# A change to a kernel

A Trainium2 kernel in raw Bass. Each change is traced through the code before it is run; then its result is given, and at the end why.

## The kernel

This version passes the check below. Parts that the changes do not touch are left out, as marked.

~~~python
from contextlib import ExitStack
import numpy as np
import concourse.bass as bass
from concourse import mybir
ALU = mybir.AluOpType
ACT = mybir.ActivationFunctionType
AX = mybir.AxisListType
F32 = mybir.dt.float32
BF16 = mybir.dt.bfloat16
F16 = mybir.dt.float16
I32 = mybir.dt.int32
U32 = mybir.dt.uint32
U8 = mybir.dt.uint8
P = 128
B, T, D = 32, 128, 128
S = 77
NT = B * T // P
# ... lines 18 to 20 left out
def cnt(value):
    return max(value, 0) if isinstance(value, int) else value
def span(n, size):
    return bass.ds(n * size, size)
# ... lines 25 to 27 left out
        self.two = self.v % 2
def pipeline(eng, units, lag, unroll, step):
    first, full = -(-(lag + unroll) // unroll), units // unroll
    def straight(t):
        step(lambda k: Unit(0, t - k, unroll) if 0 <= t - k < units else None)
    for t in range(first * unroll):
        straight(t)
    with eng.Fori(first, full) as i:
        for u in range(unroll):
            step(lambda k, u=u: Unit(i, u - k, unroll))
    for t in range(full * unroll, units + lag):
        straight(t)
# ... lines 40 to 52 left out
    def sb(self, name, shape, dtype=F32):
        return self.ctx.enter_context(self.nc.sbuf_tensor(f"{self.prefix}_{name}", shape, dtype))
# ... lines 55 to 107 left out
def rstd_block(nc, g, name, rms=False):
    with ExitStack() as ctx:
        m = Memory(nc, ctx, name)
        a, b = m.sb("a", [P, NT]), m.sb("b", [P, NT])
        shifted, rooted = m.sem("shifted"), m.sem("rooted")
# ... lines 113 to 118 left out
        def _(dve):
            ch = Chain(dve, shifted)
# ... lines 121 to 131 left out
            if rms:
# ... lines 133 to 139 left out
        def _(act):
            act.wait_ge(shifted, STEPS)
            act.activation(b[:, :], a[:, :], ACT.Sqrt).then_inc(rooted, 1)
            if rms:
                act.wait_ge(shifted, STEPS + 4)
# ... lines 145 to 172 left out
def l0_scores(nc, g, io, attn, sumsq, xn_all, xT_all):
    with ExitStack() as ctx:
# ... lines 175 to 183 left out
        normed, turned, copied, scored, tenthed, leaked, squared = (
            m.sem(k) for k in ("normed", "turned", "copied", "scored", "tenthed", "leaked", "squared"))
        block = ctx.enter_context(nc.Block())
        @block.sync
        def _(sp):
            def step(at):
                if k := at(0):
                    sp.wait_ge(scored, cnt(k.n - 3))
                    sp.dma_start(ctxT[:, k.v, :], io["ctxT"][bass.ds(k.n, 1), :, :].rearrange("a p s -> p (a s)")
                                 ).then_inc(ctx_in[k.v], 16)
            pipeline(sp, NT, 0, 4, step)
        @block.vector
        def _(dve):
# ... lines 197 to 205 left out
            pipeline(dve, NT, 3, 4, step)
        @block.tensor
        def _(pe):
            def step(at):
                if k := at(0):
                    pe.wait_ge(normed, k.n * 2 + 1)
                    pe.wait_ge(copied, cnt(k.n * 2 - 2))
                    pe.transpose(pT[k.two][:, 0:T], xn[:, k.two, :], g.ident[:, :]).then_inc(turned, 1)
                if k := at(1):
# ... lines 215 to 217 left out
                    pe.matmul(pS[k.two][0:S, 0:T], ctxT[:, k.v, :], xT[:, k.two, :],
                              start=True, stop=True).then_inc(scored, 1)
            pipeline(pe, NT, 3, 4, step)
        @block.scalar
        def _(act):
            def step(at):
                if k := at(0):
                    act.wait_ge(turned, k.n + 1)
                    act.wait_ge(scored, cnt(k.n - 1))
                    act.copy(xT[:, k.two, :], pT[k.two][:, 0:T]).then_inc(copied, 1)
                    act.copy(tile_of(xT_all, k.n), pT[k.two][:, 0:T]).then_inc(copied, 1)
                if k := at(1):
                    act.wait_ge(scored, k.n + 1)
# ... lines 231 to 237 left out
            pipeline(act, NT, 3, 4, step)
def l0_norms(nc, g, sumsq, root, nine):
    with ExitStack() as ctx:
        m = Memory(nc, ctx, "a0n")
        shifted, rooted = m.sem("shifted"), m.sem("rooted")
        block = ctx.enter_context(nc.Block())
        @block.vector
        def _(dve):
            ch = Chain(dve, shifted)
# ... lines 247 to 252 left out
        def _(act):
            act.wait_ge(shifted, 1)
            act.activation(root[:, :], sumsq[:, :], ACT.Sqrt).then_inc(rooted, 1)
def l0_mix(nc, g, io, attn, nine, xn_all, xT_all):
    with ExitStack() as ctx:
# ... lines 258 to 277 left out
        def _(sp):
# ... lines 279 to 284 left out
            pipeline(sp, NT, 0, 4, step)
# ... lines 286 to 289 left out
        def _(act):
            def step(at):
                if k := at(0):
# ... lines 293 to 300 left out
                    act.copy(xT[:, k.two, :], tile_of(xT_all, k.n)).then_inc(x_copied, 1)
                if k := at(1):
                    act.wait_ge(summed, k.n + 1)
                    act.wait_ge(ctx_part, cnt(k.n - 1))
                    act.copy(numT[:, k.two, :], pN[k.two][:, 0:T]).then_inc(num_copied, 1)
# ... lines 306 to 310 left out
            pipeline(act, NT, 4, 4, step)
        @block.tensor
        def _(pe):
# ... lines 314 to 332 left out
            pipeline(pe, NT, 4, 4, step)
        @block.vector
        def _(dve):
# ... lines 336 to 360 left out
            pipeline(dve, NT, 4, 4, step)
SPIKES = 5
def l0_feed_forward(nc, g, io):
    FC = 512 // P
    with ExitStack() as ctx:
# ... lines 366 to 377 left out
        def _(dve):
# ... lines 379 to 390 left out
                    for _ in range(1, SPIKES):
                        ch.link(dve.scalar_tensor_tensor(drive[:, :], before, 1.0, yy, ALU.is_gt, ALU.subtract))
                        ch.link(dve.scalar_tensor_tensor(mem[:, :], before, 0.9, drive[:, :], ALU.mult, ALU.subtract))
                        ch.link(dve.scalar_tensor_tensor(count[:, :], mem[:, :], 1.0, count[:, :], ALU.is_gt, ALU.add))
                        before = mem[:, :]
                    add_into_x(dve, g, ch, count[:, :], fifth[:, 0:1], k.n)
                    assert ch.n == K
            pipeline(dve, NT, 4, 4, step)
        @block.tensor
        def _(pe):
            pe.wait_ge(g.weights_in["L0f"], 16 * len(g.loads["L0f"]))
            def step(at):
                if k := at(1):
                    pe.wait_ge(copied, k.n + 1)
                    pe.wait_ge(relued, cnt(k.n - 1))
                    for c in range(FC):
                        mm = pe.matmul(pH[k.two][:, c * T:(c + 1) * T], g.w_fc[:, c * P:(c + 1) * P], xT[:, k.two, :],
                                       start=True, stop=True)
                    mm.then_inc(hidden, 1)
                if k := at(0):
                    pe.wait_ge(normed, k.n + 1)
                    pe.wait_ge(copied, cnt(k.n - 1))
                    pe.transpose(pT[k.two][:, 0:T], xn[:, k.two, :], g.ident[:, :]).then_inc(turned, 1)
                if k := at(3):
                    pe.wait_ge(squared, k.n + 1)
                    pe.wait_ge(y_copied, cnt(k.n - 1))
                    for c in range(FC):
                        mm = pe.matmul(pY[k.two][:, 0:D], sq[:, k.two, c * T:(c + 1) * T], g.w_proj[:, c, :],
                                       start=(c == 0), stop=(c == FC - 1))
                    mm.then_inc(projected, 1)
            pipeline(pe, NT, 4, 4, step)
        @block.scalar
        def _(act):
            def step(at):
                if k := at(1):
                    act.wait_ge(hidden, k.n + 1)
                    act.wait_ge(squared, cnt(k.n - 1))
                    act.activation(act1[:, k.two, :], pH[k.two][:, 0:FC * T], ACT.Relu).then_inc(relued, 1)
                if k := at(0):
                    act.wait_ge(turned, k.n + 1)
                    act.wait_ge(hidden, cnt(k.n - 1))
                    act.copy(xT[:, k.two, :], pT[k.two][:, 0:T]).then_inc(copied, 1)
                if k := at(3):
                    act.wait_ge(projected, k.n + 1)
                    act.wait_ge(spiked, cnt(k.n - 1) * K)
                    act.copy(y[:, k.two, :], pY[k.two][:, 0:D]).then_inc(y_copied, 1)
            pipeline(act, NT, 4, 4, step)
        @block.gpsimd
        def _(pool):
            def step(at):
                if k := at(2):
                    pool.wait_ge(relued, k.n + 1)
                    pool.wait_ge(projected, cnt(k.n - 1))
                    pool.tensor_tensor(sq[:, k.two, :], act1[:, k.two, :], act1[:, k.two, :], ALU.mult
                                       ).then_inc(squared, 1)
            pipeline(pool, NT, 4, 4, step)
MASK_FILL = -2.3819763e38
HIGH = 3.3e38
class Heads:
    def __init__(self, name, heads, wq, wk, wv, wo, load, gate, rope=None, rms=False, bq=None, bk=None, bv=None,
                 bo=None):
        self.name, self.heads, self.width = name, heads, D // heads
        self.wq, self.wk, self.wv, self.wo = wq, wk, wv, wo
        self.load, self.gate, self.rope, self.rms = load, gate, rope, rms
        self.bq, self.bk, self.bv, self.bo = bq, bk, bv, bo
        per = 512 // S
        self.banks = [(h, min(per, heads - h)) for h in range(0, heads, per)]
        self.chunks = -(-heads * PITCH // P)
        self.groups = [range(c, min(c + 4, self.chunks)) for c in range(0, self.chunks, 4)]
        self.blocks = len(self.groups)
PITCH = 80
PERIOD = 5
FIRST_HEAD = (0, 1, 3, 4, 5)
def attention(nc, g, io, a):
    H, W = a.heads, a.width
    SB = len(a.banks)
    with ExitStack() as ctx:
        m = Memory(nc, ctx, a.name)
# ... lines 469 to 475 stand in the diff
        nmax, total, over = m.sb("nmax", [P, 2, H]), m.sb("total", [P, 2, H]), m.sb("over", [P, 2, H])
        overx, overT, oT = m.sb("overx", [P, 2, D]), m.sb("overT", [P, 2, T]), m.sb("oT", [P, 2, T])
        pF, pQ, pO = m.ps("pF"), m.ps("pQ"), m.ps("pO")
        pS = m.ps("pS", (P, SB, 512))
        pE = [m.ps(f"pE{i}") for i in range(2)]
        ctx_in = [m.sem(f"ctx_in{i}") for i in range(4)]
        (cleared, wide_bias, bias_product, bias_steps, scaled, normed, turned, x_copied, q_made, q_steps, q_turned,
         q_copied, k_made, k_copied, spread, v_taken, scored, shifted, exped, summed, spread_over, over_turned,
         over_copied, roped, ceiled, v_spread, ex_turned, ex_copied, weighted, divided, projected, added, biased, ctx_normed, ctx_turned,
         ctx_copied) = (m.sem(k) for k in (
             "cleared", "wide_bias", "bias_product", "bias_steps", "scaled", "normed", "turned", "x_copied", "q_made",
             "q_steps", "q_turned", "q_copied", "k_made", "k_copied", "spread", "v_taken", "scored",
             "shifted", "exped", "summed", "spread_over", "over_turned", "over_copied", "roped", "ceiled", "v_spread", "ex_turned", "ex_copied",
# ... lines 489 to 495 stand in the diff
        if a.bo is not None:
            bv_wide, out_bias = m.sb("bv_wide", [P, P]), m.sb("out_bias", [P, D])
        SHIFT = 3 if a.rms else 2 * SB
        QSTEPS, QREADY = {None: (1, 1), "tables": (6, 5), "positions": (1, None)}[a.rope]
        ROPE = 4
        CLEARED = 3
        KC = 2 * T
        VC = KC + 2 * S if a.rms else T
        block = ctx.enter_context(nc.Block())
        def ex_heads(two):
            return ex[:, two, 0:H * PITCH].rearrange("p (h x) -> p h x", x=PITCH)[:, :, 0:S]
        def rows_of(slot, c):
            start = c * P % PITCH
            return ctxT[:, slot, :, :].rearrange("p a x -> p (a x)")[:, start:start + P]
        @block.sync
        def _(sp):
            def step(at):
                if k := at(0):
                    if a.rms:
                        sp.wait_ge(ctx_normed, cnt(k.n - 3))
                        sp.dma_start(ctxr[:, k.v, :], tile_rows(io["ctx"], k.n)).then_inc(ctx_in[k.v], 16)
                    else:
                        sp.wait_ge(q_made, cnt(k.n - 3))
                        sp.dma_start(ctxT[:, k.v, :, 0:S], tile_rows(io["ctxT"], k.n).unsqueeze(1).broadcast_to(
                            [P, 3, S])).then_inc(ctx_in[k.v], 16)
            sp.wait_ge(cleared, CLEARED)
            pipeline(sp, NT, 0, 4, step)
        @block.gpsimd
        def _(pool):
            for t in (vS, ex, ctxT):
                pool.memset(t[:], 0.0).then_inc(cleared, 1)
            if a.bo is not None:
                pool.wait_ge(bias_steps, 2)
            def rope(k):
                ch = Chain(pool, roped, k.n * ROPE)
                pool.wait_ge(q_steps, k.n * QSTEPS + QSTEPS)
                pool.wait_ge(q_turned, cnt(k.n - 1))
                pool.wait_ge(roped, k.n * ROPE)
                q0, q2 = (v.rearrange("p (h c f) -> p h c f", c=2, f=W // 2)
                          for v in (biased_q[:, k.two, :], swapped[:, :]))
                cos, sin = tile_of(g.cos_q, k.n), tile_of(g.sin_q, k.n)
                for half in range(2):
                    ch.mark(pool.tensor_tensor(
                        q2[:, :, half, :], q0[:, :, 1 - half, :],
                        wide(sin[:, half * W // 2:(half + 1) * W // 2], H), ALU.mult))
                ch.link(pool.tensor_tensor(qrow[:, k.two, :].rearrange("p (g f) -> p g f", f=W // 2),
                                           biased_q[:, k.two, :].rearrange("p (g f) -> p g f", f=W // 2),
                                           wide(cos, 2 * H), ALU.mult))
# ... lines 544 to 550 stand in the diff
                                       over[:, e.two, :].unsqueeze(2).broadcast_to([P, H, W]),
                                       g.ones[:, 0:D].rearrange("p (h w) -> p h w", h=H), ALU.mult
                                       ).then_inc(spread_over, 1)
                    if a.bo is not None:
                        pool.wait_ge(normed, e.n + 1)
                        pool.tensor_tensor(tile_of(g.x, e.n), tile_of(g.x, e.n), out_bias[:, :], ALU.add
                                           ).then_inc(biased, 1)
# ... lines 558 to 567 stand in the diff
                    else:
                        pool.wait_ge(k_copied, k.n + 1)
                    pool.wait_ge(scored, cnt(k.n - 1) * SB)
                    pool.tensor_tensor(kS[:, k.two, :, :], wide(kT[:, k.two, :], H), heads_mask(g, a),
# ... lines 572 to 584 stand in the diff
            if a.bo is not None:
                pe.wait_ge(wide_bias, 1)
                pe.matmul(pO[:, 0:D], bv_wide[:, :], a.wo, start=True, stop=True).then_inc(bias_product, 1)
                pe.wait_ge(bias_steps, 1)
            if a.rms:
                pe.wait_ge(scaled, 3)
            def turn(k, b):
                pe.wait_ge(ex_copied, cnt(k.n * a.blocks + b - 1))
                r = (k.two * a.blocks + b) % 2
                for j, c in enumerate(a.groups[b]):
                    t = pe.transpose(pE[r][:, j * T:(j + 1) * T], ex[:, k.two, c * P:(c + 1) * P], g.ident[:, :])
                t.then_inc(ex_turned, 1)
            def weigh(k, b):
                pe.wait_ge(ex_copied, k.n * a.blocks + b + 1)
# ... lines 599 to 605 stand in the diff
                for c in range(min(a.chunks, PERIOD)):
                    if a.rms:
                        t = pe.matmul(pQ[:, VC + c * W:VC + (c + 1) * W], rows_of(k.two, c), a.wv, start=True, stop=True)
                    else:
                        wv = a.wv.rearrange("p (g x) -> p g x", g=2)[:, :, W * FIRST_HEAD[c]:W * (FIRST_HEAD[c] + 3)]
                        t = pe.matmul(pQ[:, VC + c * 6 * W:VC + (c + 1) * 6 * W], rows_of(k.v, c), wv, start=True,
                                      stop=True)
                t.then_inc(q_made, 1)
            def q_and_k(k):
                pe.wait_ge(x_copied, k.n + 1)
                pe.wait_ge(v_taken, cnt(k.n))
                if a.rms:
                    pe.matmul(pQ[:, 0:T], a.wq[:, 0:D], xT[:, k.two, :], start=True, stop=True)
                    pe.matmul(pQ[:, T:2 * T], a.wq[:, D:2 * D], xT[:, k.two, :], start=True, stop=True)
                    pe.wait_ge(ctx_normed, k.n + 1)
                    pe.transpose(pF[:, 0:S], ctxn[:, k.two, :], g.ident[0:S, 0:S]).then_inc(ctx_turned, 1)
                    pe.wait_ge(ctx_copied, k.n + 1)
                    c = ctxT[:, k.two, 0, 0:S]
                    pe.matmul(pQ[:, KC:KC + S], a.wk[:, 0:D], c, start=True, stop=True)
                    pe.matmul(pQ[:, KC + S:KC + 2 * S], a.wk[:, D:2 * D], c, start=True, stop=True)
                    make_v(k)
                    return
                pe.wait_ge(ctx_in[k.v], k.round * 16 + 16)
                pe.matmul(pF[:, 0:S], a.wk, ctxT[:, k.v, 0, 0:S], start=True, stop=True).then_inc(k_made, 1)
                if a.rope == "positions":
                    pe.matmul(pQ[:, 0:D], xT[:, k.two, :], a.wq, start=True, stop=True)
                else:
# ... lines 633 to 639 stand in the diff
                        pe.wait_ge(q_steps, c.n * QSTEPS + QREADY)
                    else:
                        pe.wait_ge(q_copied, c.n + 1)
# ... lines 643 to 655 stand in the diff
                    pe.wait_ge(exped, e.n + 1)
                    turn(e, 0)
                if k:
                    q_and_k(k)
# ... lines 660 to 687 stand in the diff
                act.wait_ge(ex_turned, e.n * a.blocks + b + 1)
                act.wait_ge(weighted, cnt(e.n * a.blocks + b - 1))
                r = (e.two * a.blocks + b) % 2
# ... lines 691 to 697 stand in the diff
                    act.copy(xT[:, k.two, :], pF[:, 0:T]).then_inc(x_copied, 1)
                if e and not a.rms:
                    copy_heads(e, 0)
                if k and a.rms:
                    act.wait_ge(ctx_turned, k.n + 1)
                    act.wait_ge(q_made, cnt(k.n - 1))
                    act.copy(ctxT[:, k.two, :, 0:S], wide(pF[:, 0:S], 3)).then_inc(ctx_copied, 1)
                elif k:
                    act.wait_ge(k_made, k.n + 1)
# ... lines 707 to 727 stand in the diff
            dve.wait_ge(g.gates_done, 1)
            dve.wait_ge(cleared, CLEARED)
            gate = g.tanh_gate[:, a.gate:a.gate + 1]
            if a.bo is not None:
                dve.tensor_scalar(bv_wide[:, :], g.ones[:, 0:P], a.bv, None, ALU.mult).then_inc(wide_bias, 1)
                dve.wait_ge(bias_product, 1)
                ch = Chain(dve, bias_steps)
# ... lines 735 to 740 stand in the diff
                ch = Chain(dve, shifted, k.n * SHIFT)
                dve.wait_ge(scored, k.n * SB + 1)
                dve.wait_ge(ex_turned, cnt(k.n - 1) * a.blocks)
                if a.rms:
# ... lines 745 to 753 stand in the diff
                    return
                for j, (h, n) in enumerate(a.banks):
                    dve.wait_ge(scored, k.n * SB + j + 1)
                    ch.mark(dve.tensor_reduce(nmax[:, k.two, h:h + n],
                                              pS[:, j, 0:n * S].rearrange("p (h s) -> p h s", h=n), AX.X, ALU.max,
                                              negate=True))
                if between:
                    between()
                for j, (h, n) in enumerate(a.banks):
                    dve.wait_ge(shifted, k.n * SHIFT + j + 1)
                    ch.mark(dve.tensor_tensor(ex_heads(k.two)[:, h:h + n, :],
                                              pS[:, j, 0:n * S].rearrange("p (h s) -> p h s", h=n),
                                              nmax[:, k.two, h:h + n].unsqueeze(2).broadcast_to([P, n, S]), ALU.add))
                assert ch.n == SHIFT
            def take_q(k):
                ch = Chain(dve, q_steps, k.n * QSTEPS)
                dve.wait_ge(q_made, k.n + 1)
                if a.rope is None:
                    dve.wait_ge(scored, cnt(k.n - 1) * SB)
                    ch.mark(dve.tensor_scalar(qT[:, k.two, :], pQ[:, 0:T], a.bq, None, ALU.add))
                elif a.rope == "tables":
                    dve.wait_ge(scored, cnt(k.n - 1))
                    r1, r2, k1, k2 = rq[:, 0, :], rq[:, 1, :], rk[:, 0, :], rk[:, 1, :]
                    ch.mark(dve.tensor_tensor(r1, pQ[:, 0:T], g.rope_q[:, 0, :], ALU.mult))
                    ch.mark(dve.tensor_tensor(r2, pQ[:, T:2 * T], g.rope_q[:, 1, :], ALU.mult))
                    ch.mark(dve.tensor_tensor(k1, pQ[:, KC:KC + S], g.rope_k[:, 0, :], ALU.mult))
                    ch.link(dve.tensor_tensor(k2, pQ[:, KC + S:KC + 2 * S], g.rope_k[:, 1, :], ALU.mult))
                    ch.mark(dve.tensor_tensor(qT[:, k.two, :], r1, r2, ALU.add))
                    dve.wait_ge(spread, cnt(k.n - 1))
                    ch.mark(dve.tensor_tensor(kT[:, k.two, :], k1, k2, ALU.add))
                else:
                    dve.wait_ge(roped, cnt(k.n - 1) * ROPE)
                    ch.mark(dve.tensor_tensor(biased_q[:, k.two, :], pQ[:, 0:D], a.bq, ALU.add))
                assert ch.n == QSTEPS
            def take_v(k):
                C = a.chunks
                if a.rms:
# ... lines 791 to 803 stand in the diff
                        dve.wait_ge(biased, o.n + 1)
                    add_into_x(dve, g, Chain(dve, added, o.n * ADD_STEPS), pO[:, 0:D], gate, o.n)
                if k:
                    dve.wait_ge(turned, cnt(k.n - 1))
                    layer_norm(dve, g, xn[:, k.two, :], k.n).then_inc(normed, 1)
                    if a.rms:
                        dve.wait_ge(ctx_in[k.v], k.round * 16 + 16)
                        dve.wait_ge(ctx_turned, cnt(k.n - 1))
                        dve.tensor_scalar(ctxn[:, k.two, :], ctxr[:, k.v, :], g.ctx_rstd[:, bass.ds(k.n, 1)], None,
                                          ALU.mult).then_inc(ctx_normed, 1)
                if e:
                    dve.wait_ge(exped, e.n + 1)
                    dve.wait_ge(spread_over, cnt(e.n - 1))
                    dve.tensor_reduce(total[:, e.two, :], ex_heads(e.two), AX.X, ALU.add).then_inc(summed, 1)
                    dve.wait_ge(summed, e.n * 2 + 1)
                    dve.reciprocal(over[:, e.two, :], total[:, e.two, :]).then_inc(summed, 1)
                if c:
                    shift(c, add_in if o else None)
                elif o:
                    add_in()
                if k:
                    take_q(k)
                    take_v(k)
                if e:
                    dve.wait_ge(weighted, e.n * a.blocks + a.blocks)
# ... lines 829 to 835 stand in the diff
    return g.head_mask[a.heads].unsqueeze(2).broadcast_to([P, a.heads, S])
def tile_rows(ap, n):
    return ap[bass.ds(n, 1), :, :].rearrange("a p s -> p (a s)")
def ctx_rms(nc, g):
    with ExitStack() as ctx:
        m = Memory(nc, ctx, "cr")
        a, b = m.sb("a", [S, NT]), m.sb("b", [S, NT])
        shifted, rooted = m.sem("shifted"), m.sem("rooted")
        block = ctx.enter_context(nc.Block())
        @block.vector
        def _(dve):
            dve.wait_ge(g.weights_in["L2a"], 16 * len(g.loads["L2a"]))
            ch = Chain(dve, shifted)
            ch.mark(dve.tensor_scalar(a[:, :], g.ctx_sum2[:, :], 1.0 / D, 1e-6, ALU.mult, ALU.add))
            ch.mark(dve.tensor_scalar(g.rms_scale[:, :], g.rms_scale[:, :], 1.0, None, ALU.add))
            dve.wait_ge(rooted, 1)
            ch.mark(dve.reciprocal(g.ctx_rstd[:, :], b[:, :]))
        @block.scalar
        def _(act):
            act.wait_ge(shifted, 1)
            act.activation(b[:, :], a[:, :], ACT.Sqrt).then_inc(rooted, 1)
ROPE_BASE = 10000.0
TWO_PI = (6.28125, 0.0019350051879882812, 3.0199159819e-07)
NEAREST = 12582912.0
HALF_PI = 1.5707963267948966
def rope_angles(nc, g):
    F = 4
    with ExitStack() as ctx:
        m = Memory(nc, ctx, "ra")
        pos = m.sb("posf", [P, NT])
        ang, turns, low = m.sb("ang", [P, NT, F]), m.sb("turns", [P, NT, F]), m.sb("low", [P, NT, F])
        steps, waved = m.sem("steps"), m.sem("waved")
        READY = 11
        block = ctx.enter_context(nc.Block())
        @block.vector
        def _(dve):
            dve.wait_ge(g.weights_in["L3a"], 16 * len(g.loads["L3a"]))
            ch = Chain(dve, steps)
            ch.link(dve.tensor_scalar(pos[:, :], g.pos[:, :], 1.0, None, ALU.mult))
            for f in range(F):
                inverse = float(np.float32(1.0) / np.float32(ROPE_BASE) ** np.float32(2 * f / (2 * F)))
                last = dve.tensor_scalar(ang[:, :, f], pos[:, :], inverse, None, ALU.mult)
                (ch.mark if f < F - 1 else ch.link)(last)
            ch.link(dve.tensor_scalar(turns[:, :, :], ang[:, :, :], 1.0 / (2 * np.pi), NEAREST, ALU.mult, ALU.add))
            ch.link(dve.tensor_scalar(turns[:, :, :], turns[:, :, :], -NEAREST, None, ALU.add))
            for part in TWO_PI:
                ch.link(dve.scalar_tensor_tensor(ang[:, :, :], turns[:, :, :], -part, ang[:, :, :], ALU.mult, ALU.add))
            ch.link(dve.tensor_scalar(ang[:, :, :], ang[:, :, :], 3.1415925, -3.1415925, ALU.min, ALU.max))
            ch.link(dve.scalar_tensor_tensor(low[:, :, :], ang[:, :, :], -1.0, ang[:, :, :], ALU.mult, ALU.min))
            ch.mark(dve.tensor_scalar(low[:, :, :], low[:, :, :], HALF_PI, None, ALU.add))
            assert ch.n == READY + 2
            dve.wait_ge(waved, 2)
            ch.mark(dve.tensor_scalar(g.sin_q[:, :, 0:F], g.sin_q[:, :, F:2 * F], -1.0, None, ALU.mult))
        @block.scalar
        def _(act):
            act.wait_ge(steps, READY + 2)
            act.activation(g.sin_q[:, :, F:2 * F], ang[:, :, :], ACT.Sin).then_inc(waved, 1)
            act.activation(g.cos_q[:, :, :], low[:, :, :], ACT.Sin).then_inc(waved, 1)
class Mixture:
    def __init__(self, name, kind, choices, tiles, row, hidden, load, gate, wg, bg, w_up, w_down, b_up=None,
                 b_down=None):
        self.name, self.kind, self.choices, self.tiles, self.row = name, kind, choices, tiles, row
        self.hidden, self.load, self.gate = hidden, load, gate
        self.wg, self.bg, self.w_up, self.w_down, self.b_up, self.b_down = wg, bg, w_up, w_down, b_up, b_down
CHOICES = 2
TOP2_TILES = -(-(CHOICES * NT + E - 1) // 4) * 4
CAPACITY = B * T // E
CHOSEN_TILES = B * T // P
NOWHERE = 60000.0
def moe_front(nc, g, mix, rows, logits):
    with ExitStack() as ctx:
        m = Memory(nc, ctx, mix.name + "f")
        xn = m.sb("xn", [P, 4, D])
        xT = m.sb("xT", [P, 2, T])
        pT, pG = ([m.ps(f"{k}{i}") for i in range(2)] for k in ("pT", "pG"))
        stored = [m.sem(f"stored{i}") for i in range(4)]
        normed, turned, copied, scored, biased = (m.sem(k) for k in ("normed", "turned", "copied", "scored", "biased"))
        block = ctx.enter_context(nc.Block())
        @block.vector
        def _(dve):
# ... lines 916 to 919 left out
            def step(at):
# ... lines 921 to 924 left out
                if k := at(2):
                    dve.wait_ge(scored, k.n + 1)
                    dve.tensor_tensor(tile_of(logits, k.n), pG[k.two][:, 0:E], mix.bg, ALU.add).then_inc(biased, 1)
            pipeline(dve, NT, 3, 4, step)
        @block.tensor
        def _(pe):
            for name in ("moe", mix.load):
                pe.wait_ge(g.weights_in[name], 16 * len(g.loads[name]))
            def step(at):
                if k := at(1):
                    pe.wait_ge(copied, k.n + 1)
                    pe.wait_ge(biased, cnt(k.n - 1))
                    pe.matmul(pG[k.two][:, 0:E], xT[:, k.two, :], mix.wg, start=True, stop=True).then_inc(scored, 1)
                if k := at(0):
                    pe.wait_ge(normed, k.n + 1)
                    pe.wait_ge(copied, cnt(k.n - 1))
                    pe.transpose(pT[k.two][:, 0:T], xn[:, k.v, :], g.ident[:, :]).then_inc(turned, 1)
            pipeline(pe, NT, 3, 4, step)
        @block.scalar
        def _(act):
            def step(at):
                if k := at(0):
                    act.wait_ge(turned, k.n + 1)
                    act.wait_ge(scored, cnt(k.n - 1))
                    act.copy(xT[:, k.two, :], pT[k.two][:, 0:T]).then_inc(copied, 1)
            pipeline(act, NT, 3, 4, step)
        @block.sync
        def _(sp):
# ... lines 953 to 956 left out
            pipeline(sp, NT, 3, 4, step)
# ... lines 958 to 963 left out
def route_top2(nc, g, mix, logits, slots, weight, tile_expert, parity):
    with ExitStack() as ctx:
# ... lines 966 to 980 left out
        def _(dve):
# ... lines 982 to 984 left out
            if mix.kind == "softmax_first":
                ch.link(dve.tensor_reduce(row[:, :], logits[:, :, :], AX.X, ALU.max, negate=True))
                ch.link(dve.tensor_tensor(sc[:, :, :], logits[:, :, :], each_expert(row[:, :]), ALU.add))
                note("shifted")
# ... lines 989 to 1009 left out
            else:
                ch.link(dve.tensor_tensor(value[1][:, :], value[1][:, :], value[0][:, :], ALU.subtract))
                note("shifted")
# ... lines 1013 to 1046 left out
        def _(act):
            act.wait_ge(steps, marks["shifted"])
# ... lines 1049 to 1056 left out
def build_index(nc, g, mix, slots, index):
    C, N = mix.choices, mix.tiles
    own = mix.kind == "experts_choose"
    reach = N // E if own else N
    with ExitStack() as ctx:
# ... lines 1062 to 1077 left out
        def _(dve):
# ... lines 1079 to 1096 left out
            pipeline(dve, NT, 0, 4, step)
# ... lines 1098 to 1100 left out
        def _(pe):
            pe.wait_ge(cleared, 1)
            pe.matmul(pI[:, 0:N], zero[:, :], zero[:, 0:N], start=True, stop=True)
            def step(at):
                k = at(0)
                pe.wait_ge(made, k.n * K + K)
                for c in range(C):
                    to = slice(c * reach, (c + 1) * reach) if own else slice(0, N)
                    mm = pe.matmul(pI[:, to], columns[:, k.two, c, :], value[:, k.two, c, :], start=False, stop=True,
                                   skip_group_check=True)
                mm.then_inc(placed, 1)
            pipeline(pe, NT, 0, 4, step)
def choose_tokens(nc, g, mix, logits, slots, weight, rows):
    H2, R2 = 2, NT // 2
    with ExitStack() as ctx:
# ... lines 1116 to 1134 left out
        def _(dve):
# ... lines 1136 to 1147 left out
            ch.link(dve.tensor_scalar(diag[:, :], g.ident[0:E, 0:E], best8[:, :], None, ALU.mult))
            product("best")
            ch.link(dve.tensor_tensor(shift[:, :, :], logits[:, :, :], each_tile(pM[:, 0:E]), ALU.subtract))
            marks["shifted"] = ch.n
# ... lines 1152 to 1219 left out
        def _(act):
            act.wait_ge(steps, marks["shifted"])
            act.activation(shift[:, :, :], shift[:, :, :], ACT.Exp).then_inc(exped, 1)
        @block.tensor
        def _(pe):
# ... lines 1225 to 1231 left out
            for h in range(H2):
                pe.transpose(pL[:, h * P:(h + 1) * P], logits[:, h * R2:(h + 1) * R2, :].rearrange("p n e -> p (n e)"),
                             g.ident[:, :])
            pe.transpose(pM[0:E, 0:P], best[:, :], g.ident[:, :]).then_inc(counted, 1)
# ... lines 1236 to 1251 left out
            for h in range(H2):
                t = pe.transpose(pL[:, h * P:(h + 1) * P], run[:, h, :], g.ident[:, :])
# ... lines 1254 to 1261 left out
def run_experts(nc, g, mix, rows, index, tile_expert, parity, results):
    N, R, FH = mix.tiles, mix.row, mix.hidden
    HC = FH // P
    gelu, chosen = mix.kind == "logits_first", mix.kind == "experts_choose"
    with ExitStack() as ctx:
# ... lines 1267 to 1281 left out
        if chosen:
            to, share, noted = m.sb("to", [P, 4], U32), m.sb("share", [P, 4]), m.sem("noted")
# ... lines 1284 to 1291 left out
        def _(pool):
# ... lines 1293 to 1296 left out
            def step(at):
# ... lines 1298 to 1311 left out
                if chosen and (k := at(7)):
# ... lines 1313 to 1319 left out
                    pool.indirect_dma_start(results, bass.IndirectOffsetOnAxis(ap=to[:, k.v:k.v + 1], axis=0),
                                            y[:, k.v, :], None, compute_op=ALU.add).then_inc(y_out[k.v], 16)
            pipeline(pool, N, 8, 4, step)
# ... lines 1323 to 1326 left out
        def _(sp):
# ... lines 1328 to 1334 left out
            pipeline(sp, N, 8, 4, step)
# ... lines 1336 to 1338 left out
        def _(pe):
            def step(at):
# ... lines 1341 to 1346 left out
                if k := at(3):
                    pe.wait_ge(xg_in[k.v], k.round * 16 + 16)
                    pe.wait_ge(x_copied, cnt(k.n - 1))
                    pe.transpose(pX[k.two][:, 0:P], xg[:, k.v, 0:D], g.ident[:, :]).then_inc(turned, 1)
                if k := at(5 + gelu):
                    pe.wait_ge(gates, k.n * GATE + GATE)
                    pe.wait_ge(h_copied, cnt(k.n - 1))
                    for c in range(HC):
                        t = pe.transpose(pH[k.two][:, c * P:(c + 1) * P], gated[:, k.two, c * P:(c + 1) * P],
                                         g.ident[:, :])
# ... lines 1357 to 1365 left out
            pipeline(pe, N, 8, 4, step)
        @block.scalar
        def _(act):
            def step(at):
                if k := at(3):
                    act.wait_ge(turned, k.n + 1)
                    act.wait_ge(upped, cnt(k.n - 1))
                    act.copy(xT[:, k.two, :], pX[k.two][:, 0:P]).then_inc(x_copied, 1)
                if k := at(5 + gelu):
                    act.wait_ge(h_turned, k.n + 1)
                    act.wait_ge(downed, cnt(k.n - 1))
                    act.copy(hT[:, k.two, :], pH[k.two][:, 0:FH]).then_inc(h_copied, 1)
# ... lines 1378 to 1386 left out
            pipeline(act, N, 8, 4, step)
        @block.vector
        def _(dve):
            def step(at):
# ... lines 1391 to 1424 left out
                if k := at(6 + gelu):
# ... lines 1426 to 1432 left out
                    elif chosen:
# ... lines 1434 to 1436 left out
                        ch.mark(dve.tensor_scalar(to[:, k.v:k.v + 1], index[:, bass.ds(k.n, 1)], 1.0, None, ALU.mult))
                    else:
                        ch.mark(dve.tensor_scalar(y[:, k.v, :], pY[k.two][:, 0:D], 1.0, None, ALU.mult))
            pipeline(dve, N, 8, 4, step)
def combine_top2(nc, g, mix, results, slots, weight):
    C = CHOICES
    with ExitStack() as ctx:
# ... lines 1444 to 1452 left out
        def _(pool):
# ... lines 1454 to 1465 left out
            pipeline(pool, NT, 3, 4, step)
        @block.vector
        def _(dve):
# ... lines 1469 to 1480 left out
            pipeline(dve, NT, 3, 4, step)
def mixture(nc, g, mix, rows, results):
    C, N = mix.choices, mix.tiles
# ... lines 1484 to 1501 left out
def build(nc, io, out):
    with ExitStack() as ctx:
# ... lines 1504 to 1511 left out
        g.ident = m.sb("ident", [P, P])
# ... lines 1513 to 1527 left out
        g.up16, g.before, g.ones16 = m.sb("up16", [P, P], F16), m.sb("before", [P, P], BF16), m.sb("ones16", [P, P], BF16)
# ... lines 1529 to 1538 left out
        g.mask8 = mask_words[:, :].bitcast(U8)
# ... lines 1540 to 1542 left out
        w = {
            "start": [(g.ident[:, :], io["ident"]), (g.gates[:, 0:4], row_bcast(io["g_xattn"])),
# ... lines 1545 to 1580 left out
        heads2 = Heads("a2", 4, w2[:, 0:2 * D], w2[:, 2 * D:4 * D], w2[:, 4 * D:4 * D + 32], w2[:, 4 * D + 32:],
                       "L2a", 2, rope="tables", rms=True)
        heads3 = Heads("a3", 16, w3[:, 0:D], w3[:, D:2 * D], w3[:, 2 * D:3 * D], w3[:, 3 * D:], "L3a", 3,
                       rope="positions", bq=b3[:, 2:2 + D], bk=b3[:, 0:1], bv=b3[:, 1:2], bo=b3[:, 2 + D:])
        blocks = [
# ... lines 1586 to 1589 left out
            lambda: (rstd_block(nc, g, "r4", rms=True), ctx_rms(nc, g), attention(nc, g, io, heads2)),
# ... lines 1591 to 1596 left out
        for b in (BLOCKS or range(8)):
            blocks[b]()
# ... lines 1599 to 1607 left out
def kernel(**inputs):
# ... lines 1609 to 1620 left out
    def rope(positions):
        angle = positions.astype(np.float32)[None, :] / timescale[part % 16][:, None]
# ... lines 1623 to 1626 left out
    def chunks(v):
        return v.reshape(E, -1, P, D).transpose(2, 0, 1, 3).reshape(P, -1)
    at = np.arange(P)
# ... lines 1630 to 1635 left out
    arrays = {
        "own": own.reshape(P, -1).astype(np.float32),
        "own_of3": np.repeat(own_of3, 8, axis=2).reshape(P, -1).astype(np.float32),
        "up1": beside(np.concatenate([a["L1_ffn_w1"], a["L1_ffn_w3"]], axis=2)), "down1": chunks(a["L1_ffn_w2"]),
        "up3": beside(np.concatenate([a["L3_ffn_W1"], a["L3_ffn_W3"]], axis=1).transpose(0, 2, 1)),
        "down3": chunks(a["L3_ffn_W2"].transpose(0, 2, 1)),
        "up2": beside(a["L2_ffn_W1"]), "down2": chunks(a["L2_ffn_W2"]),
# ... lines 1643 to 1656 left out
        "ident": np.eye(P, dtype=np.float32),
# ... lines 1658 to 1664 left out
        "rope_q": rope(np.arange(S, S + T)), "rope_k": rope(np.arange(S)),
# ... lines 1666 to 1680 left out
~~~

## The check

Each version is built for the chip and then run in the instruction-level simulator with its race detector on. The run must end, and the outputs must be finite and agree with the reference within bounds. A version can fail by a data race, a semaphore race, a deadlock, NaN or inf, wrong values, a read of memory that it has not written, or a refusal by the build. The simulator fills memory that was never written with NaN and refuses most reads of bytes that still belong to an earlier tile. The race detector takes semaphore waits and drains, with what follows from them, as order. Queue order serves between TensorE's matmuls and transposes, except in the row-tile case below; on another engine it does not order a compute instruction's write after an earlier compute instruction's read, whatever the distance. It also counts as data races, when nothing orders them, two engines on one PSUM bank and 32-partition quadrant, reads included; two matmuls from different row tiles of one tiling mode into one bank and quadrant; and two Pool instructions in which different Q7 cores both read or both write the same 16 partitions, the cores being counted from each operand's start partition. A wait on an engine's compute instruction covers its earlier compute instructions. Most reads of SBUF or PSUM bytes last written under another tensor's name are refused, padding included.

## Change 1, to the kernel above

~~~diff
--- before.py
+++ after.py
@@ -469,7 +469,7 @@
         xn, xT = m.sb("xn", [P, 2, D]), m.sb("xT", [P, 2, T])
         qT, kT = m.sb("qT", [P, 2, T]), m.sb("kT", [P, 2, S])
         kS = m.sb("kS", [P, 2, H, S])
-        vS = m.sb("vS", [P, 2, a.chunks * D])
+        vS = m.sb("vS", [P, 4, a.chunks * D])
         ctxT = m.sb("ctxT", [P, 4, 3, PITCH])
         ex = m.sb("ex", [P, 2, a.chunks * P])
         exT = m.sb("exT", [P, 2, 4 * T])
@@ -489,7 +489,7 @@
              "weighted", "divided", "projected", "added", "biased", "ctx_normed", "ctx_turned", "ctx_copied"))
         if a.rms:
             ctxr, ctxn = m.sb("ctxr", [S, 4, D]), m.sb("ctxn", [S, 2, D])
-            ceiling, v_one = m.sb("ceiling", [P, 2, S]), m.sb("v_one", [P, 2, a.chunks * W])
+            ceiling, v_one = m.sb("ceiling", [P, NT * S]), m.sb("v_one", [P, 2, a.chunks * W])
             rq, rk = m.sb("rq", [P, 2, T]), m.sb("rk", [P, 2, S])
         if a.rope == "positions":
             qrow, biased_q, swapped = m.sb("qrow", [P, 2, D]), m.sb("biased_q", [P, 2, D]), m.sb("swapped", [P, D])
@@ -544,7 +544,7 @@
                 ch.mark(pool.tensor_tensor(qrow[:, k.two, :], qrow[:, k.two, :], swapped[:, :], ALU.add))
                 assert ch.n == ROPE
             def step(at):
-                if e := at(2):
+                if e := at(3):
                     pool.wait_ge(summed, e.n * 2 + 2)
                     pool.wait_ge(over_turned, cnt(e.n - 1))
                     pool.tensor_tensor(overx[:, e.two, :].rearrange("p (h w) -> p h w", h=H),
@@ -558,10 +558,6 @@
                 k = at(0)
                 if k and a.rope == "positions":
                     rope(k)
-                if k and a.rms:
-                    pool.wait_ge(shifted, cnt(k.n - 1) * SHIFT)
-                    pool.tensor_scalar(ceiling[:, k.two, :], g.mask8[:, span(k.n, S)], HIGH, MASK_FILL, ALU.mult,
-                                       ALU.add).then_inc(ceiled, 1)
                 if k:
                     if a.rms:
                         pool.wait_ge(q_steps, k.n * QSTEPS + QSTEPS)
@@ -572,13 +568,13 @@
                                        ALU.mult).then_inc(spread, 1)
                 if k and a.rms:
                     pool.wait_ge(v_taken, k.n + 1)
-                    pool.wait_ge(weighted, cnt(k.n - 1) * a.blocks)
+                    pool.wait_ge(weighted, cnt(k.n - 3) * a.blocks)
                     shape = [P, a.chunks, H, W]
-                    pool.tensor_tensor(vS[:, k.two, :].rearrange("p (c h w) -> p c h w", h=H, w=W),
+                    pool.tensor_tensor(vS[:, k.v, :].rearrange("p (c h w) -> p c h w", h=H, w=W),
                                        v_one[:, k.two, :].rearrange("p (c w) -> p c w", w=W).unsqueeze(2
                                                                                                    ).broadcast_to(shape),
                                        g.own_head.unsqueeze(3).broadcast_to(shape), ALU.mult).then_inc(v_spread, 1)
-            pipeline(pool, NT, 3, 4, step)
+            pipeline(pool, NT, 4, 4, step)
         @block.tensor
         def _(pe):
             pe.wait_ge(g.weights_in[a.load], 16 * len(g.loads[a.load]))
@@ -599,7 +595,7 @@
                 r = (k.two * a.blocks + b) % 2
                 for j, c in enumerate(a.groups[b]):
                     start = c * D - (0 if a.rms else W * (FIRST_HEAD[c % PERIOD] + c // PERIOD * H // 2))
-                    t = pe.matmul(pO[:, 0:T], vS[:, k.two, start:start + D], exT[:, r, j * T:(j + 1) * T],
+                    t = pe.matmul(pO[:, 0:T], vS[:, k.v, start:start + D], exT[:, r, j * T:(j + 1) * T],
                                   start=(c == 0), stop=(c == a.chunks - 1))
                 t.then_inc(weighted, 1)
             def make_v(k):
@@ -633,7 +629,7 @@
                     pe.matmul(pQ[:, 0:T], a.wq, xT[:, k.two, :], start=True, stop=True)
                 make_v(k)
             def step(at):
-                k, c, e, o = at(0), at(1), at(2), at(3)
+                k, r, c, e, o = (at(lag) for lag in range(5))
                 if c:
                     pe.wait_ge(spread, c.n + 1)
                     if QREADY:
@@ -643,13 +639,16 @@
                     pe.wait_ge(shifted, c.n * SHIFT)
                     for j, (h, n) in enumerate(a.banks):
                         pe.matmul(pS[:, j, 0:n * S], qT[:, c.two, :],
-                                      kS[:, c.two, h:h + n, :].rearrange("p h s -> p (h s)"), start=True, stop=True
-                                      ).then_inc(scored, 1)
+                                  kS[:, c.two, h:h + n, :].rearrange("p h s -> p (h s)"), start=True, stop=True
+                                  ).then_inc(scored, 1)
                 if o:
                     pe.wait_ge(divided, o.n + 1)
                     pe.matmul(pO[:, 0:D], oT[:, o.two, :], a.wo, start=True, stop=True).then_inc(projected, 1)
                 if k:
-                    pe.wait_ge(over_copied, cnt(k.n - 2))
+                    pe.wait_ge(ctx_copied if a.rms else k_copied, k.n)
+                    pe.wait_ge(over_copied, cnt(k.n - 3))
+                    if a.rope == "positions":
+                        pe.wait_ge(q_copied, cnt(k.n - 1))
                     pe.wait_ge(normed, k.n + 1)
                     pe.transpose(pF[:, 0:T], xn[:, k.two, :], g.ident[:, :]).then_inc(turned, 1)
                 if e:
@@ -660,28 +659,28 @@
                 if e:
                     if a.blocks > 1:
                         turn(e, 1)
+                    pe.wait_ge(spread_over, e.n + 1)
+                    if k:
+                        pe.wait_ge(ctx_copied if a.rms else k_copied, k.n + 1)
+                    else:
+                        pe.wait_ge(over_copied, e.n)
+                        if a.rope == "positions":
+                            pe.wait_ge(q_copied, min(e.n + 2, NT))
+                    pe.transpose(pF[:, 0:T], overx[:, e.two, :], g.ident[:, :]).then_inc(over_turned, 1)
                     pe.wait_ge(v_spread if a.rms else v_taken, e.n + 1)
                     pe.wait_ge(added, e.n * ADD_STEPS)
                     for b in range(a.blocks):
                         weigh(e, b)
                         if b + 2 < a.blocks:
                             turn(e, b + 2)
-                if k and a.rope == "positions":
-                    pe.wait_ge(roped, k.n * ROPE + ROPE)
-                    pe.wait_ge(k_copied, k.n + 1)
-                    pe.transpose(pF[:, 0:T], qrow[:, k.two, :], g.ident[:, :]).then_inc(q_turned, 1)
-                if e:
-                    pe.wait_ge(spread_over, e.n + 1)
-                    if not k:
-                        pe.wait_ge(over_copied, cnt(e.n))
-                    elif a.rope == "positions":
-                        pe.wait_ge(q_copied, k.n + 1)
-                    elif a.rms:
-                        pe.wait_ge(ctx_copied, k.n + 1)
-                    else:
+                if r and a.rope == "positions":
+                    pe.wait_ge(roped, r.n * ROPE + ROPE)
+                    if e:
+                        pe.wait_ge(over_copied, e.n + 1)
+                    elif k:
                         pe.wait_ge(k_copied, k.n + 1)
-                    pe.transpose(pF[:, 0:T], overx[:, e.two, :], g.ident[:, :]).then_inc(over_turned, 1)
-            pipeline(pe, NT, 3, 4, step)
+                    pe.transpose(pF[:, 0:T], qrow[:, r.two, :], g.ident[:, :]).then_inc(q_turned, 1)
+            pipeline(pe, NT, 4, 4, step)
         @block.scalar
         def _(act):
             def copy_heads(e, b):
@@ -691,7 +690,7 @@
                 n = len(a.groups[b]) * T
                 act.copy(exT[:, r, 0:n], pE[r][:, 0:n]).then_inc(ex_copied, 1)
             def step(at):
-                k, c, e = at(0), at(1), at(2)
+                k, r, c, e = (at(lag) for lag in range(4))
                 if k:
                     act.wait_ge(turned, k.n + 1)
                     act.wait_ge(q_made, cnt(k.n - 1))
@@ -707,21 +706,21 @@
                     act.wait_ge(spread, cnt(k.n - 1))
                     act.activation(kT[:, k.two, :], pF[:, 0:S], ACT.Identity, bias=a.bk).then_inc(k_copied, 1)
                 if e:
-                    for b in range(0 if a.rms else 1, a.blocks):
-                        copy_heads(e, b)
-                if k and a.rope == "positions":
-                    act.wait_ge(q_turned, k.n + 1)
-                    act.wait_ge(scored, cnt(k.n - 1) * SB)
-                    act.copy(qT[:, k.two, :], pF[:, 0:T]).then_inc(q_copied, 1)
-                if e:
+                    copy_heads(e, 0 if a.rms else 1)
                     act.wait_ge(over_turned, e.n + 1)
                     act.wait_ge(divided, cnt(e.n - 1))
                     act.copy(overT[:, e.two, :], pF[:, 0:T]).then_inc(over_copied, 1)
+                    for b in range(2, a.blocks):
+                        copy_heads(e, b)
+                if r and a.rope == "positions":
+                    act.wait_ge(q_turned, r.n + 1)
+                    act.wait_ge(scored, cnt(r.n - 1) * SB)
+                    act.copy(qT[:, r.two, :], pF[:, 0:T]).then_inc(q_copied, 1)
                 if c:
                     act.wait_ge(shifted, c.n * SHIFT + SHIFT)
                     e1 = ex_heads(c.two)
                     act.activation(e1, e1, ACT.Exp, scale=float(W) ** -0.5).then_inc(exped, 1)
-            pipeline(act, NT, 3, 4, step)
+            pipeline(act, NT, 4, 4, step)
         @block.vector
         def _(dve):
             dve.wait_ge(g.weights_in[a.load], 16 * len(g.loads[a.load]))
@@ -735,6 +734,8 @@
                 ch.link(dve.tensor_tensor(out_bias[:, :], pO[:, 0:D], a.bo, ALU.add))
                 ch.mark(dve.tensor_scalar(out_bias[:, :], out_bias[:, :], gate, None, ALU.mult))
             if a.rms:
+                dve.tensor_scalar(ceiling[:, :], g.mask8, HIGH, MASK_FILL, ALU.mult, ALU.add).then_inc(ceiled, 1)
+                dve.wait_ge(ceiled, 1)
                 for w in (a.wq, a.wk, a.wv):
                     dve.tensor_scalar(w, w, g.rms_scale[:, 0:1], None, ALU.mult).then_inc(scaled, 1)
             def shift(k, between):
@@ -745,9 +746,8 @@
                     e1 = ex_heads(k.two)
                     if between:
                         between()
-                    dve.wait_ge(ceiled, k.n + 1)
                     ch.link(dve.tensor_tensor(e1, pS[:, 0, 0:H * S].rearrange("p (h s) -> p h s", h=H),
-                                              wide(ceiling[:, k.two, :], H), ALU.min))
+                                              wide(ceiling[:, span(k.n, S)], H), ALU.min))
                     ch.link(dve.tensor_reduce(nmax[:, k.two, :], e1, AX.X, ALU.max, negate=True))
                     ch.mark(dve.tensor_tensor(e1, e1, nmax[:, k.two, :].unsqueeze(2).broadcast_to([P, H, S]), ALU.add))
                     assert ch.n == SHIFT
@@ -791,13 +791,13 @@
                     dve.wait_ge(v_spread, cnt(k.n - 1))
                     dve.tensor_scalar(v_one[:, k.two, :], pQ[:, VC:VC + C * W], 1.0, None, ALU.mult).then_inc(v_taken, 1)
                 else:
-                    dve.wait_ge(weighted, cnt(k.n - 1) * a.blocks)
+                    dve.wait_ge(weighted, cnt(k.n - 3) * a.blocks)
                     v = pQ[:, VC:VC + C * 3 * W].rearrange("p (c g w) -> p g c w", g=2, w=3 * W)
-                    to = vS[:, k.two, :].rearrange("p (g c x) -> p g c x", g=2, x=D)[:, :, :, 0:3 * W]
+                    to = vS[:, k.v, :].rearrange("p (g c x) -> p g c x", g=2, x=D)[:, :, :, 0:3 * W]
                     own = g.own_head_of3.unsqueeze(1).broadcast_to([P, 2, PERIOD, 3 * W])
                     dve.tensor_tensor(to, v, own, ALU.mult).then_inc(v_taken, 1)
             def step(at):
-                k, c, e, o = at(0), at(1), at(2), at(3)
+                k, c, e, o = at(0), at(2), at(3), at(4)
                 def add_in():
                     dve.wait_ge(projected, o.n + 1)
                     if a.bo is not None:
@@ -829,7 +829,7 @@
                     dve.wait_ge(over_copied, e.n + 1)
                     dve.wait_ge(projected, cnt(e.n - 1))
                     dve.tensor_tensor(oT[:, e.two, :], pO[:, 0:T], overT[:, e.two, :], ALU.mult).then_inc(divided, 1)
-            pipeline(dve, NT, 3, 4, step)
+            pipeline(dve, NT, 4, 4, step)
 def wide(ap, heads):
     return ap.unsqueeze(1).broadcast_to([ap.shape[0], heads, ap.shape[1]])
 def heads_mask(g, a):
~~~

### Trace

1. The diff in order.
- `vS` grows from 2 to 4 slots; `ceiling` becomes `[P, NT * S]`.
- Pool: spreads `overx` at lag 3 instead of 2, loses the per-unit `ceiling` write, and writes `vS[:, k.v]` behind `weighted` of k-3.
- PE: lags are now k, r, c, e, o = 0 to 4. The waits on bank `pF` are rewritten, and the over transpose moves before the weighing. The `qrow` transpose uses r.
- ACT: over copy before `copy_heads(e, 2)`, q copy for r.
- DVE: one `ceiling` build, lags 2, 3, 4, `vS[:, k.v]`.
- All four pipelines have lag 4.

2. Trips. With lag 4 and unroll 4, `first` is ceil(8/4) = 2 and `full` is 8. Steps t = 0..7 are straight, the loop covers t = 8..31, and the tail is t = 32..35. At t = 8 the lag-4 unit is 4, so every lag exists in the loop. `min(e.n + 2, NT)` sits under `not k`, which only occurs in the tail, where numbers are plain integers.

3. `vS`, four slots. Is slot k.v free when written? Unit k-4 used it. `pool.wait_ge(weighted, cnt(k.n - 3) * a.blocks)` and its DVE twin both require units 0..k-4 to be weighed. Unit 4 waits for 1 × blocks, unit 31 for 28 × blocks. The reader in `weigh` uses `vS[:, k.v, ...]` after `v_spread` or `v_taken` e+1. The zeroing `pool.memset(t[:], 0.0)` covers all four slots, and DVE waits for `cleared` 3 first. On Pool itself, `v_taken` k+1 follows DVE's cleared wait, so the write comes after the memset.

4. `ceiling`. DVE writes it whole, increments `ceiled`, and waits `ceiled` 1 before any read; the old per-unit waits are gone from both engines. Source `g.mask8` was formerly read by Pool at unit 0 behind `shifted` 0, so it needed no wait inside this block; DVE waits for `L2a` besides. The operation is one uint8 SBUF input with two immediates, legal on VectorE. Values are 9.2e37 or -2.38e38, both finite. The read `ceiling[:, span(k.n, S)]` ends at 31*77+77 = 2464, the full width. The declaration of `mask_words` is left out, so equality of its width with 2464 stays open; 616 words give exactly that.

5. Removed Pool wait `shifted` k-1 protected only `ceiling`. `kS` has `scored`, `overx` has `over_turned`, `vS` has `weighted`. The removed DVE wait on `ceiled` k+1 could have supplied order for others, but `over` has `spread_over`, `v_one` has `v_spread`, and `kT` has `spread`.

6. Bank `pF`, positions case. Step t writes, in order, x(t), k(t), over(t-3), q(t-1).
- x(5) waits `k_copied` 5, `over_copied` 2 and `q_copied` 4: units k4, over1 and q3, exactly the three writes of step 4.
- k(t) waits `x_copied` t+1.
- over(t-3) waits `k_copied` k+1.
- q(t-1) waits `over_copied` e+1; at t = 1 and 2, with no e, it waits `k_copied` k+1.

The Trainium skill says a TensorE write and a ScalarE read on one PSUM bank and quadrant collide, so each pair needs such a wait; each has one.

7. Tail of `pF`. At t = 32, over 29 waits `over_copied` 29 (over 28) and `q_copied` min(31, 32) = 31 (q30); k31 was already waited for by over 28. Then q31 waits `over_copied` 30. At t = 33, over 30 waits 30 and 32. At t = 34, over 31 waits 31 and min(33, 32) = 32. All counts are reachable. The rms and plain variants drop q and use `ctx_copied` or `k_copied`.

8. ACT's fixed `copy_heads(e, 0 if a.rms else 1)` needs block 1 to exist when not rms. The non-rms `vS` view is multiplied with a `[P, 2, PERIOD, 3 * W]` operand, so chunks = 10 and blocks = 3. Rms has 4*80/128 rounded up = 3 chunks, blocks = 1, and `range(2, 1)` is empty.

9. Can the new ACT and PE orders block each other at t? PE turns block 0, makes k, turns block 1, transposes over, weighs 0, turns 2. ACT copies x, block 0, k, block 1, over, block 2. `copy_heads(e, 2)` needs `weighted` 3e+1, which PE gives after needing only `ex_copied` 3e+1. The over copy needs `over_turned`, issued before any weighing. Pool's `spread_over` needs `summed`, produced by DVE from `exped` e+1, an ACT event of step t-1. No cycle there.

10. Remaining waits at t. PE's c = t-2 needs `q_copied` c+1: ACT did that at t-1. `added` e units needs `add_in` of o = t-4, which DVE performs inside `shift(c)` after scores and projection that PE issued first. `roped` for r comes from Pool step t-1. `weighted` k-3 comes from PE step t-1. All point backward or earlier in the same step.

11. Did the longer c lag remove indirect order? `rq` and `rk` are single copies. Formerly `scored` of k-1 covered DVE's reads of unit k-1 before the next `take_q`; now only k-2 is covered that way. Another path remains: PE's `pe.wait_ge(v_taken, cnt(k.n))` follows DVE's `take_v(k-1)`, behind those reads, and DVE then waits `q_made` k+1. That restores the order.

12. `ex[two]` at shift(c): `ex_turned` covers PE for c-2. DVE's own reduce read of unit c-2 was followed by `dve.wait_ge(summed, e.n * 2 + 1)` one step earlier. `nmax` is ordered since PE waits `shifted` c*SHIFT before `scored`. `swapped` has `roped` k*ROPE.

13. Two-slot buffers with longer life. `kS` k waits `scored` through k-2, given at the start of PE step k. `qT` is written for k (DVE) or r (ACT) under the same count of `scored`. `qrow` waits `q_turned` through k-2, which PE gives at step k-1. `oT` waits `projected` through e-2, PE step e+2. No slot is overwritten early, and none waits on a later step.

14. `pO`: the projection waits `divided` o+1, weighing waits `added` through e-1. With lags 3 and 4 the distance stays one step, so nothing changes. PSUM banks total 3 + SB + 2, at most 8. SBUF grows by 10240 bytes per partition for 16 heads, or 3072 + 9240 for rms. The total cannot be formed because `build` is partly left out.

15. Weighing: no fault follows from the printed lines. The riskiest access is the new `qrow` transpose into `pF`, closed by `pe.wait_ge(over_copied, e.n + 1)` before it and `pe.wait_ge(q_copied, cnt(k.n - 1))` before the next x. Unseen mask width and space are the residue. The forecast is a pass.

Verdict before the run: it passes the check (chance of passing: 86 in 100).

### Result

The version passed the check.

## Why change 1 passed

A near version failed with a data race:

~~~text
PsumBankConflict: PSUM bank conflict (core 0): PE WRITE(a1_pF) and the earlier Activation READ(a1_pF) both use PSUM bank 0, partitions 0-31, and nothing orders them: the earlier instruction is Activation instruction #423 and engine PE is only synchronized with Activation instructions through #422.
Prior Instruction I-3909 : ACT Activation wait:S[a1_spread]>=0 out=[dt.float32@a1_kT_set:[[154, 128], [1, 77]]] in=[dt.float32@a1_pF_set:[[512, 128], [1, 77]], dt.float32@g_b_l1_set+1:[[131, 128], [1, 1]], 1, 0] func=ActivationFunctionType.Identity  update:S[a1_k_copied]++1
[cut]
~~~

From that version to this one:

~~~diff
--- before.py
+++ after.py
@@ -646,4 +646,5 @@
                     pe.matmul(pO[:, 0:D], oT[:, o.two, :], a.wo, start=True, stop=True).then_inc(projected, 1)
                 if k:
+                    pe.wait_ge(ctx_copied if a.rms else k_copied, k.n)
                     pe.wait_ge(over_copied, cnt(k.n - 3))
                     if a.rope == "positions":
~~~

The bank `pF` is the weak place: for each unit, PE writes x, k and over into it, with positions also q, and ACT reads each. At t = 1 PE writes x(1) while ACT may still be reading k(0). `pe.wait_ge(ctx_copied if a.rms else k_copied, k.n)` demands `k_copied` 1 first. The near version lacks only that line.

There x(1) waits `over_copied` 0 and `normed` 2, neither of which follows ACT's read of k(0). PE knows ACT only through `x_copied` 1, which k(0)'s matmul waited for. The message fits: ACT's `Identity` read into `a1_kT` is #423 and PE is ordered through #422. Its `a1_spread` >= 0 fits units 0 and 1; unit 0 is likely.

By the code, x(2) and x(3) would be exposed too in a variant with neither positions nor rms; with positions the q transposes of t = 1 and 2 wait `k_copied` k+1. From t = 3 the over transpose waits `k_copied`, so x(4) is ordered through `over_copied` 1.

In the passing kernel before the change, scoring ran at lag 1. At t = 1 `pe.wait_ge(spread, c.n + 1)` came first, and Pool gives `spread` only after `k_copied` 1. The diff moves scoring to lag 2, which loses that order.

The rule is in the message and in the PSUM skill page: two engines on one bank and quadrant need an order. A collision on the chip was not run.

The trace in hindsight. Step 6 decided it: it cites `k_copied` 5 for x(5). But that trip does not need the line, since `over_copied` 2 already implies over(1), which waited `k_copied` 5; x(1) to x(3) were not traced. Step 11 asked which order the longer lag removed and missed `spread`. Step 15 calls the `qrow` transpose riskiest; the near run points to x after k.

False: step 6, "exactly the three writes of step 4": there are four, x(4) being covered by k(4)'s `x_copied` 5. Step 9, "after needing only `ex_copied` 3e+1": PE also waits `spread_over`, `k_copied` or `over_copied`, `v_taken` and `added`.

The pass settles the mask width and space left open in steps 4 and 14, which rested on left-out lines.

To carry over. When a pipeline stage moves to a later lag, list the orders its waits gave other accesses, and trace a shared PSUM bank through the first trips, before the later stages have started and their waits apply.
